# Dispatch phase: LayerNorm inverse root moved to GpSimd, top-2 weights from Tanh, residual and normalise run two groups ahead

A Trainium2 kernel in raw Bass, reviewed for correctness before it was run.

## The reference

~~~python
import numpy as np
import jax
import jax.numpy as jnp
def _softmax(x, axis=-1):
    return jax.nn.softmax(x, axis=axis)
def _gelu(x):
    return jax.nn.gelu(x, approximate=True)
def _silu(x):
    return jax.nn.silu(x)
def _sigmoid(x):
    return jax.nn.sigmoid(x)
def _layernorm(x, axis=-1, eps=1e-05):
    m = jnp.mean(x, axis=axis, keepdims=True)
    v = jnp.var(x, axis=axis, keepdims=True)
    return (x - m) / jnp.sqrt(v + eps)
def _scatter_add(tgt, idx, src, axis=0):
    return tgt.at[idx].add(src)
def _segment_sum(src, seg, n):
    return jax.ops.segment_sum(src, seg, n)
kernel_name = 'mk_seq_postln_d1_jaxref_r8_d7ed37'
def setup_inputs(seed: int=0):
    np.random.seed(seed)
    _w = jnp.asarray
    def _L0_attn_setup():
        import jax, jax.numpy as jnp
        from jax import lax
        import numpy as np
        D_MODEL = 128
        K = 32
        K_Q = 4
        N_ANCHOR = 4
        N_DECAY = K - N_ANCHOR
        M = 8
        KS = 4
        H = D_MODEL // K
        N_REP = K // K_Q
        DIM_K = D_MODEL
        DIM_DECAY = K
        DIM_Q = K_Q * H * M * 2
        TOTAL = DIM_K + DIM_DECAY + DIM_Q
        B, L = (2, 256)
        key = jax.random.key(seed)
        ks = jax.random.split(key, 8)
        x = jax.random.normal(ks[0], (B, L, D_MODEL), jnp.float32)
        W_in = jax.random.normal(ks[1], (D_MODEL, TOTAL), jnp.float32) * D_MODEL ** (-0.5)
        conv_k = jax.random.normal(ks[2], (KS, 1, DIM_K + DIM_DECAY), jnp.float32) * 0.3
        grid = np.linspace(-np.pi / 3, np.pi / 3, M)
        theta = jnp.asarray(np.tile(grid.reshape(1, 1, 1, 1, M), (1, 1, K, H, 1)), jnp.float32)
        decay_slopes = jnp.log(jnp.exp(jnp.asarray(np.geomspace(0.001, 0.1, N_DECAY), jnp.float32)) - 1.0)
        anchor_slopes = jnp.log(jnp.exp(jnp.asarray(np.geomspace(0.01, 0.1, N_ANCHOR), jnp.float32)) - 1.0)
        score_scale = jnp.ones((K,), jnp.float32)
        lim = float(np.sqrt(6.0 / (H + H)))
        W_re = jax.random.uniform(ks[3], (H, H), jnp.float32, -lim, lim)
        W_im = jax.random.uniform(ks[4], (H, H), jnp.float32, -lim, lim)
        norm_scale = jnp.ones((2 * H,), jnp.float32)
        W_out = jax.random.normal(ks[5], (D_MODEL, D_MODEL), jnp.float32) * D_MODEL ** (-0.5)
        return dict(x=x, W_in=W_in, conv_k=conv_k, theta=theta, decay_slopes=decay_slopes, anchor_slopes=anchor_slopes, score_scale=score_scale, W_re=W_re, W_im=W_im, norm_scale=norm_scale, W_out=W_out)
    _L0_attn_in = _L0_attn_setup()
    def _L0_ffn_setup():
        import jax, jax.numpy as jnp
        import numpy as np
        TOP_K = 2
        def _mlp(x, w_fc, w_proj):
            return jnp.square(jax.nn.relu(x @ w_fc.T)) @ w_proj.T
        key = jax.random.key(seed)
        ks = jax.random.split(key, 6)
        B, S, D, E = (4, 256, 128, 8)
        d_ff = 4 * D
        x = jax.random.normal(ks[0], (B, S, D), dtype=jnp.float32)
        router_w = jax.random.normal(ks[1], (E, D), dtype=jnp.float32) * 0.02
        w_fc = jax.random.normal(ks[2], (E, d_ff, D), dtype=jnp.float32) * 0.02
        w_proj = jax.random.normal(ks[3], (E, D, d_ff), dtype=jnp.float32) * 0.02
        shared_fc = jax.random.normal(ks[4], (d_ff, D), dtype=jnp.float32) * 0.02
        shared_proj = jax.random.normal(ks[5], (D, d_ff), dtype=jnp.float32) * 0.02
        return {'x': x, 'router_w': router_w, 'w_fc': w_fc, 'w_proj': w_proj, 'shared_fc': shared_fc, 'shared_proj': shared_proj}
    _L0_ffn_in = _L0_ffn_setup()
    _d = {'L0_attn_x': _L0_attn_in['x'], 'L0_attn_W_in': _L0_attn_in['W_in'], 'L0_attn_conv_k': _L0_attn_in['conv_k'], 'L0_attn_theta': _L0_attn_in['theta'], 'L0_attn_decay_slopes': _L0_attn_in['decay_slopes'], 'L0_attn_anchor_slopes': _L0_attn_in['anchor_slopes'], 'L0_attn_score_scale': _L0_attn_in['score_scale'], 'L0_attn_W_re': _L0_attn_in['W_re'], 'L0_attn_W_im': _L0_attn_in['W_im'], 'L0_attn_norm_scale': _L0_attn_in['norm_scale'], 'L0_attn_W_out': _L0_attn_in['W_out'], 'L0_ffn_router_w': _L0_ffn_in['router_w'], 'L0_ffn_w_fc': _L0_ffn_in['w_fc'], 'L0_ffn_w_proj': _L0_ffn_in['w_proj'], 'L0_ffn_shared_fc': _L0_ffn_in['shared_fc'], 'L0_ffn_shared_proj': _L0_ffn_in['shared_proj']}
    _x0 = _d['L0_attn_x']
    _d['L0_attn_x'] = jax.random.normal(jax.random.fold_in(jax.random.key(seed), 1), (4, 1024, 128), dtype=_x0.dtype)
    del _x0
    return _d
def reference(L0_attn_x, L0_attn_W_in, L0_attn_conv_k, L0_attn_theta, L0_attn_decay_slopes, L0_attn_anchor_slopes, L0_attn_score_scale, L0_attn_W_re, L0_attn_W_im, L0_attn_norm_scale, L0_attn_W_out, L0_ffn_router_w, L0_ffn_w_fc, L0_ffn_w_proj, L0_ffn_shared_fc, L0_ffn_shared_proj):
    def _L0_attn_ref(x, W_in, conv_k, theta, decay_slopes, anchor_slopes, score_scale, W_re, W_im, norm_scale, W_out):
        import jax, jax.numpy as jnp
        from jax import lax
        import numpy as np
        D_MODEL = 128
        K = 32
        K_Q = 4
        N_ANCHOR = 4
        N_DECAY = K - N_ANCHOR
        M = 8
        KS = 4
        H = D_MODEL // K
        N_REP = K // K_Q
        DIM_K = D_MODEL
        DIM_DECAY = K
        DIM_Q = K_Q * H * M * 2
        TOTAL = DIM_K + DIM_DECAY + DIM_Q
        B, L = (2, 256)
        b, l, _ = x.shape
        z = x @ W_in
        z_mem = z[..., :DIM_K + DIM_DECAY]
        q_raw = z[..., DIM_K + DIM_DECAY:]
        zp = jnp.pad(z_mem, ((0, 0), (KS - 1, 0), (0, 0)))
        z_mem = lax.conv_general_dilated(zp, conv_k, window_strides=(1,), padding='VALID', dimension_numbers=('NWC', 'WIO', 'NWC'), feature_group_count=DIM_K + DIM_DECAY)
        k_val = z_mem[..., :DIM_K].reshape(b, l, K, H)
        s_raw = z_mem[..., -K:].reshape(b, l, K, 1)
        q = q_raw.reshape(b, l, K_Q, H, M, 2)
        q_re, q_im = (q[..., 0], q[..., 1])
        pos = jnp.arange(l, dtype=jnp.float32)
        slopes_d = jax.nn.softplus(decay_slopes).reshape(1, 1, N_DECAY, 1)
        dist = jnp.maximum(jnp.float32(l - 1) - pos, 0.0)
        lw_d = -slopes_d * dist[None, :, None, None]
        slopes_a = jax.nn.softplus(anchor_slopes).reshape(1, 1, N_ANCHOR, 1)
        lw_a = -slopes_a * pos[None, :, None, None]
        log_tw = jnp.concatenate([lw_d, lw_a], axis=2)
        log_p = jnp.clip(score_scale[None, None, :, None] * s_raw, -20.0, 20.0)
        p_w = jnp.exp(log_p + log_tw)
        phi = k_val[..., None] * theta
        re_k = jnp.cos(phi)
        im_k = jnp.sin(phi)
        den = jnp.cumsum(p_w[..., 0], axis=1)
        pwb = p_w[..., None]
        num_re = jnp.cumsum(pwb * re_k, axis=1)
        num_im = jnp.cumsum(pwb * im_k, axis=1)
        inv = lax.rsqrt(jnp.maximum(den, 0.0001))
        inv = (inv * inv)[..., None, None]
        s_re = (num_re * inv).reshape(b, l, K_Q, N_REP, H, M)
        s_im = (num_im * inv).reshape(b, l, K_Q, N_REP, H, M)
        qr = q_re.reshape(b, l, K_Q, 1, H, M)
        qi = q_im.reshape(b, l, K_Q, 1, H, M)
        out_re = jnp.sum(s_re * qr + s_im * qi, axis=-1).reshape(b, l, K, H)
        out_im = jnp.sum(s_im * qr - s_re * qi, axis=-1).reshape(b, l, K, H)
        y_re = out_re * norm_scale[:H] * jnp.diagonal(W_re)
        y_im = out_im * norm_scale[H:] * jnp.diagonal(W_im)
        y = jax.nn.silu((y_re + y_im).reshape(b, l, DIM_K))
        return y @ W_out
    def _L0_ffn_ref(x, router_w, w_fc, w_proj, shared_fc, shared_proj):
        import jax, jax.numpy as jnp
        import numpy as np
        TOP_K = 2
        def _mlp(x, w_fc, w_proj):
            return jnp.square(jax.nn.relu(x @ w_fc.T)) @ w_proj.T
        B, S, D = x.shape
        E = router_w.shape[0]
        T = B * S
        flat = x.reshape(T, D)
        logits = flat @ router_w.T
        probs = jax.nn.softmax(logits.astype(jnp.float32), axis=-1)
        topk_p, topk_i = jax.lax.top_k(probs, TOP_K)
        topk_w = (topk_p / jnp.maximum(topk_p.sum(-1, keepdims=True), 1e-09)).astype(flat.dtype)
        combine = jnp.zeros((T, E), dtype=flat.dtype)
        combine = combine.at[jnp.arange(T)[:, None], topk_i].add(topk_w)
        out = jnp.zeros_like(flat)
        for e in range(E):
            out = out + _mlp(flat, w_fc[e], w_proj[e]) * combine[:, e:e + 1]
        out = out + _mlp(flat, shared_fc, shared_proj)
        return out.reshape(B, S, D)
    x = L0_attn_x
    x = _layernorm(x + _L0_attn_ref(x, L0_attn_W_in, L0_attn_conv_k, L0_attn_theta, L0_attn_decay_slopes, L0_attn_anchor_slopes, L0_attn_score_scale, L0_attn_W_re, L0_attn_W_im, L0_attn_norm_scale, L0_attn_W_out), axis=-1)
    x = _layernorm(x + _L0_ffn_ref(x, L0_ffn_router_w, L0_ffn_w_fc, L0_ffn_w_proj, L0_ffn_shared_fc, L0_ffn_shared_proj), axis=-1)
    return x
_drawn_inputs = setup_inputs
def setup_inputs(seed=0):
    import zlib
    import numpy as np
    out = dict(_drawn_inputs(seed))
    spreads = {'L0_attn_score_scale': (1.0, 0.6), 'L0_attn_norm_scale': (1.0, 0.2)}
    factors = {'L0_attn_anchor_slopes': 35.712,
     'L0_ffn_router_w': 3.247,
     'L0_ffn_w_fc': 3.095,
     'L0_ffn_w_proj': 2.816}
    for name, (base, spread) in spreads.items():
        noise = np.random.default_rng([zlib.crc32(name.encode()), seed]).standard_normal(out[name].shape)
        drawn = base * np.exp(spread * noise) if base else spread * noise
        out[name] = jnp.asarray(drawn.astype(out[name].dtype))
    for name, factor in factors.items():
        out[name] = (out[name] * factor).astype(out[name].dtype)
    return out
~~~

## The kernel before

This version passed the check below.

Parts that the change does not touch are left out, as marked.

~~~python
from contextlib import ExitStack
import concourse.bass as bass
from concourse import mybir
ALU = mybir.AluOpType
ACT = mybir.ActivationFunctionType
AX = mybir.AxisListType
F32 = mybir.dt.float32
F32R = mybir.dt.float32r
I32 = mybir.dt.int32
U32 = mybir.dt.uint32
P = 128
D = 128
B, L = 4, 1024
TPB = L // P
NT = B * TPB
K, H, M, KQ = 32, 4, 8, 4
REP = K // KQ
KH = K * H
HM = H * M
NF = KH * M
TAPS = 4
HALO = TAPS - 1
E, FF = 8, 512
FC = FF // P
NE = E + 1
GT = 4
BLANK = 4
KG = 64
GK = KH // KG
U = 4
NG = NT // GT
NTOK = B * L
SG = NG // 2
NCONST = 22 + GK * M + KG + TAPS * KH
ROWS = 256
TILES = (2 * NTOK + E * (ROWS - 1)) // ROWS
REGION = NTOK
TABLE = E * REGION + E * ROWS
RW = D + 2
NOWHERE = 1 << 20
ROUND = 12582912.0
TURN = 6.283185
HALF_PI = 1.5707963267948966
EPS = 1e-5
def build(nc, x, x_T, w_mem, w_query, consts, dist, tabs, W_out, router_T, w_up, w_down, out):
    ctx = ExitStack()
    def sb(name, shape, dt=F32):
        return ctx.enter_context(nc.sbuf_tensor(name, shape, dt))
    with ctx:
# ... lines 50 to 56 left out
        table = nc.dram_tensor("table_scratch", (TABLE, RW), F32, kind="Internal").ap()
        pick_dram = nc.dram_tensor("pick_scratch", (2 * NTOK, D), F32, kind="Internal").ap()
# ... lines 59 to 61 left out
def memory(nc, x_T, w_mem, w_query, consts_d, dist_d, tabs, W_out, router_T, x,
           x_tok, y_all, ident, tri, rows, w_out, routerT, table):
    with ExitStack() as c:
        def sb(name, shape, dt=F32):
            return c.enter_context(nc.sbuf_tensor("memory_" + name, shape, dt))
        def ps(name, shape):
            return c.enter_context(nc.psum_tensor("memory_" + name, shape, F32))
        def sem(name):
            return c.enter_context(nc.semaphore("memory_" + name))
        QK = KQ * HM
# ... lines 72 to 156 left out
        HL = L // 2
        FILLS = TABLE // (P * BLANK)
        CHUNKS = ((0, 256), (256, 512), (512, 1024))
# ... lines 160 to 162 left out
        INVERT = {4: 0, 8: 1, 12: 2, 16: 3, 20: 4, 24: 5, 28: 6, 30: 7}
# ... lines 164 to 196 left out
        def _(act):
# ... lines 198 to 202 left out
            def exp_p(n):
                act.wait_ge(lp_ready, n + 1)
                a, e = CHUNKS[n]
                nc.scalar.activation(pT[:, a:e], lp[:, a:e], ACT.Exp).then_inc(p_exp, 1)
            def keep_p(n):
                act.wait_ge(p_turned, n + 1)
# ... lines 209 to 223 left out
            def rounding(i):
                act.wait_ge(ph_done, i + 1)
                if i >= U:
                    act.wait_ge(sum_done, 2 * (i - U) + 2)
                nc.scalar.activation(feat[:, i % U, 0], ph[:], ACT.Copy, bias=ROUND).then_inc(rnd_done, 1)
            def sine(i):
                act.wait_ge(frac_done, i + 1)
# ... lines 231 to 243 left out
            act.wait_ge(soft_in, 1)
            nc.scalar.activation(sp[:, 1:2], sp[:, 0:1], ACT.Exp).then_inc(soft_exp, 1)
            act.wait_ge(th_made, 1)
            nc.scalar.copy(thst[:, 0], th_f[:]).then_inc(th_high, 1)
# ... lines 248 to 284 left out
        @block.gpsimd
        def _(pool):
            n = [0]
            def link(ins):
                n[0] += 1
                ins.then_inc(pchain, 1)
                pool.wait_ge(pchain, n[0])
            pool.wait_ge(consts_in, 16)
            pool.wait_ge(th_scaled, 1)
            nc.gpsimd.tensor_tensor(th_f[:].rearrange("p g (k m) -> p g k m", m=M),
                                    band.unsqueeze(1).unsqueeze(3).broadcast_to([P, GK, KG, M]),
                                    theta4[:].unsqueeze(2).broadcast_to([P, GK, KG, M]), ALU.mult
                                    ).then_inc(th_made, 1)
            pool.wait_ge(th_high, 1)
            pool.wait_ge(th_made, 1)
            nc.gpsimd.tensor_tensor(thst[:, 1], th_f[:], thst[:, 0].bitcast(F32), ALU.subtract).then_inc(th_low, 1)
            pool.wait_ge(coef_done, 1)
            pool.wait_ge(wq_in, 16)
            def by_h(v):
                return v.unsqueeze(1).unsqueeze(3).broadcast_to([P, KQ, H, M])
# ... lines 305 to 310 left out
            link(nc.gpsimd.tensor_tensor(qhm(wq_t[:, 1]), im, by_h(ncoef[:, 1]), ALU.mult))
            nc.gpsimd.tensor_tensor(wq[:], wq[:], wq_t[:], ALU.add).then_inc(wq_made, 1)
            def weigh(i):
                j, b = i // B, i % B
                pool.wait_ge(feat_done, i + 1)
                pool.wait_ge(p_kept, 1 if j < 2 else 2 if j < 4 else 3)
                pv = p_tok[:, j, b, :].unsqueeze(2).broadcast_to([P, K, HM])
                for h in range(2):
# ... lines 319 to 321 left out
            def carry(i):
                b = i % B
                pool.wait_ge(wfeat_done, i + 1)
                pool.wait_ge(rows_kept, 2 * (i - B) + 2)
                nc.gpsimd.sem_inc(carry_due, 1)
                pool.dma_start(feat[0:1, i % U].rearrange("p h c -> p (h c)"), last_rows[P - 1:P, b, :],
                               accum_op=ALU.add).then_inc(carried[b], 16)
            def scale(j):
                pool.wait_ge(red_done, GT * (j + 1))
                pool.wait_ge(inverted, j + 1)
                nc.gpsimd.tensor_tensor(
                    y_all[:, GT * j:GT * j + GT, :].rearrange("p b (k h) -> p b k h", h=H),
# ... lines 334 to 341 left out
            scale(TPB - 1)
            pool.wait_ge(y_done, TPB)
        @block.tensor
        def _(pe):
# ... lines 346 to 435 left out
            for i in range(NT):
# ... lines 437 to 439 left out
                if j + 2 < TPB:
                    value(j + 2, b)
                if b % 2 == 1 and i + 1 < NT:
                    queries((i + 1) // 2)
                sums(i)
# ... lines 445 to 449 left out
        def _(dve):
# ... lines 451 to 464 left out
            dve.wait_ge(consts_in, 16)
            link(nc.vector.tensor_scalar(sp[:, 2:3], slope, -1.0, None, ALU.mult))
            nc.vector.tensor_tensor(sp[:, 0:1], slope, sp[:, 2:3], ALU.min).then_inc(soft_in, 1)
            nc.vector.tensor_scalar(theta4[:].rearrange("p g m -> p (g m)"), theta_c, 0.15915494309189535, None,
                                    ALU.mult).then_inc(th_scaled, 1)
            link(nc.vector.tensor_tensor(coef[:].rearrange("p i h -> p (i h)"), norm8, diag8, ALU.mult))
            nc.vector.tensor_scalar(ncoef[:], coef[:], -1.0, None, ALU.mult).then_inc(coef_done, 1)
            dve.wait_ge(w_arrived, 16)
            nc.vector.tensor_tensor(wconv[:], taps_row, w_in[:, 0:KH].unsqueeze(1).broadcast_to([P, TAPS, KH]),
                                    ALU.mult).then_inc(wconv_made, 1)
            dve.wait_ge(soft_exp, 1)
            ex, zt, z2, acc = sp[:, 1:2], sp[:, 3:4], sp[:, 4:5], sp[:, 5:6]
            link(nc.vector.tensor_scalar(zt, ex, 2.0, None, ALU.add))
            link(nc.vector.reciprocal(z2, zt))
            link(nc.vector.tensor_tensor(zt, z2, ex, ALU.mult))
            link(nc.vector.tensor_tensor(z2, zt, zt, ALU.mult))
# ... lines 481 to 483 left out
            link(nc.vector.tensor_scalar(acc, acc, zt, 2.0, ALU.mult, ALU.mult))
            link(nc.vector.tensor_scalar(sp[:, 6:7], slope, 0.0, None, ALU.max))
            link(nc.vector.tensor_scalar(sp[:, 7:8], acc, sp[:, 6:7], -1.0, ALU.add, ALU.mult))
            def logits(n):
                dve.wait_ge(z_kept, n + 1)
                a, e = CHUNKS[n]
                link(nc.vector.tensor_scalar(lp[:, a:e], zs[:, a:e], taps_s[:, 0:1], None, ALU.mult))
                for t in range(1, TAPS):
                    link(nc.vector.scalar_tensor_tensor(lp[:, a:e], zs[:, a + t:e + t], taps_s[:, t:t + 1],
                                                        lp[:, a:e], ALU.mult, ALU.add))
                link(nc.vector.tensor_scalar(lp[:, a:e], lp[:, a:e], score, 20.0, ALU.mult, ALU.min))
                link(nc.vector.tensor_scalar(lp[:, a:e], lp[:, a:e], -20.0, None, ALU.max))
                if n < 2:
                    dve.wait_ge(dist_in[n], 16)
# ... lines 498 to 506 left out
            def keep_den(h):
                dve.wait_ge(den_turned, h + 1)
                nc.vector.tensor_scalar(inv_den[:, 4 * h:4 * h + 4].rearrange("p j b k -> p (j b k)"), pq_v, 1e-4,
                                        None, ALU.max).then_inc(den_kept, 1)
            def invert(j):
                dve.wait_ge(den_kept, 1 + j // 4)
                v = inv_den[:, j].rearrange("p b k -> p (b k)")
                nc.vector.reciprocal(v, v).then_inc(inverted, 1)
            def k_part(j):
                dve.wait_ge(k_high, j + 1)
                for g in range(GK):
                    v, o = slice(g * KG, (g + 1) * KG), slice((1 - g) * KG, (2 - g) * KG)
                    last = nc.vector.tensor_tensor(kst[o, j % 2, g, :], pk[v, :], kst[v, j % 2, g, :].bitcast(F32),
                                                   ALU.subtract)
                last.then_inc(k_low, 1)
            def fraction(i):
                dve.wait_ge(rnd_done, i + 1)
                v = feat[:, i % U, 0]
                nc.vector.scalar_tensor_tensor(v, v, -ROUND, ph[:], ALU.add, ALU.subtract).then_inc(frac_done, 1)
            def read_out(i):
                j, b = i // B, i % B
# ... lines 528 to 538 left out
            def reduce(i):
                j, b = i // B, i % B
                dve.wait_ge(prod_done, 2 * i + 2)
                if b == 0 and j >= 2:
                    dve.wait_ge(y_done, j - 1)
                nc.vector.tensor_reduce(y_raw[:, j % 2, b, :], prod[:].rearrange("p h (c m) -> p c h m", m=M),
# ... lines 545 to 553 left out
            for i in range(NT):
                j, b = i // B, i % B
                if i + 3 < NT:
                    fraction(i + 3)
                if b == 3 and j + 2 < TPB:
                    k_part(j + 2)
                read_out(i)
# ... lines 561 to 567 left out
def mixture(nc, x_tok, y_all, ident, tri, rows, w_out, routerT, w_up, w_down, table, pick_dram, out):
    with ExitStack() as ctx:
        w1 = ctx.enter_context(nc.sbuf_tensor("w1", [P, NE, FF], F32))
        w2 = ctx.enter_context(nc.sbuf_tensor("w2", [P, NE, FC, D], F32))
        expert = ctx.enter_context(nc.sbuf_tensor("expert", [1, TILES], I32))
        start = ctx.enter_context(nc.sbuf_tensor("start", [1, TILES], I32))
# ... lines 574 to 576 left out
def dispatch(nc, x_tok, y_all, ident, tri, rows, w_out, routerT, w_up, w_down, w1, w2, expert, start, table):
    MOST = REGION // ROWS
    with ExitStack() as c:
        def sb(name, shape, dt=F32):
            return c.enter_context(nc.sbuf_tensor("dispatch_" + name, shape, dt))
        def ps(name, shape):
            return c.enter_context(nc.psum_tensor("dispatch_" + name, shape, F32))
        def sem(name):
            return c.enter_context(nc.semaphore("dispatch_" + name))
        xrow = sb("xrow", [P, 2, NT, RW])
        x1T = sb("x1T", [P, NT, P])
        syT = sb("syT", [P, 2, GT * P])
        res = sb("res", [P, GT, D])
        stats = sb("stats", [P, GT, 6])
        mv = sb("mv", [P, GT, 2])
        lnv = sb("lnv", [P, GT])
        root = sb("root", [P, GT])
        newton = sb("newton", [P, 2, GT])
        rstd = sb("rstd", [P, GT])
        eps = sb("eps", [P, 1])
        ones = sb("ones", [P, P])
        off = sb("off", [P, E])
        lg = sb("lg", [P, GT, E])
        best = sb("best", [P, GT, E])
        which = sb("which", [P, GT, E], U32)
        gap = sb("gap", [P, GT])
        ratio = sb("ratio", [P, GT])
        norm = sb("norm", [P, GT])
        hot = sb("hot", [P, 2, 2, GT, E])
        sel = sb("sel", [P, 2, GT, E])
        part = sb("part", [P, E])
        seen = sb("seen", [P, 2, E])
        base = sb("base", [P, GT, E])
        hit = sb("hit", [P, 2, GT, E])
        spot = sb("spot", [P, 2, GT])
        slot = sb("slot", [P, 2, NT], U32)
        steps = sb("steps", [P, MOST])
# ... lines 614 to 621 left out
        pb = ps("pb", [P, GT * D])
        px = ps("px", [P, GT * P])
        pl = ps("pl", [P, GT * E])
        pr = ps("pr", [P, GT * E + E])
        sph = [ps(f"sph{i}", [P, GT * P]) for i in range(2)]
        spo = ps("spo", [P, GT * D])
        shared_in = sem("shared_in")
        experts_in = sem("experts_in")
        chain = sem("chain")
        eps_set = sem("eps_set")
        ones_set = sem("ones_set")
        silu_done = sem("silu_done")
        yT_done = sem("yT_done")
        yT_kept = sem("yT_kept")
        proj_done = sem("proj_done")
        var_done = sem("var_done")
        ln_done = sem("ln_done")
        root_done = sem("root_done")
        x1_done = sem("x1_done")
        row_done = sem("row_done")
        xT_done = sem("xT_done")
        xT_kept = sem("xT_kept")
        log_done = sem("log_done")
        log_kept = sem("log_kept")
        gap_done = sem("gap_done")
        ratio_done = sem("ratio_done")
        sel_done = sem("sel_done")
        seen_done = sem("seen_done")
# ... lines 650 to 661 left out
        token = rows[:, P:P + NT]
        def group(g):
            return slice(g * GT, (g + 1) * GT)
        @block.sync
# ... lines 666 to 675 left out
        def _(pe):
            def turn_y(g):
                pe.wait_ge(silu_done, g + 1)
                if g:
                    pe.wait_ge(yT_kept, g)
                for t in range(GT):
                    last = nc.tensor.transpose(pa[:, t * P:(t + 1) * P], y_all[:, g * GT + t, :], ident[:])
                last.then_inc(yT_done, 1)
            def project(g):
                pe.wait_ge(yT_kept, g + 1)
                if g:
                    pe.wait_ge(x1_done, g)
                for t in range(GT):
                    last = nc.tensor.matmul(pb[:, t * D:(t + 1) * D], syT[:, g % 2, t * P:(t + 1) * P], w_out[:],
                                            start=True, stop=True)
                last.then_inc(proj_done, 1)
            def turn_x(g):
                pe.wait_ge(x1_done, g + 1)
                if g:
                    pe.wait_ge(xT_kept, g)
                for t in range(GT):
                    last = nc.tensor.transpose(px[:, t * P:(t + 1) * P], xrow[:, 0, g * GT + t, 0:D], ident[:])
                last.then_inc(xT_done, 1)
            def route(g):
                pe.wait_ge(xT_kept, g + 1)
                if g:
# ... lines 702 to 719 left out
            def total():
                pe.wait_ge(seen_done, NG + 1)
                nc.tensor.matmul(pr[:, GT * E:], ones[:], seen[:, NG % 2], start=True, stop=True).then_inc(total_done, 1)
            def up(g, q):
                n = g * FC + q
# ... lines 725 to 728 left out
                nc.tensor.matmul(sph[q % 2][:], w1[:, E, q * P:(q + 1) * P],
                                 x1T[:, group(g), :].rearrange("p t c -> p (t c)"), start=True, stop=True
                                 ).then_inc(up_done, 1)
            def down(g, t):
                if t == 0:
                    pe.wait_ge(hid_done, g * FC + FC)
                    if g:
                        pe.wait_ge(added, g)
                for q in range(FC):
                    last = nc.tensor.matmul(spo[:, t * D:(t + 1) * D], shid[:, g % 2, q, t * P:(t + 1) * P],
                                            w2[:, E, q, :], start=(q == 0), stop=(q == FC - 1))
                if t == GT - 1:
                    last.then_inc(down_done, 1)
            turn_y(0)
            turn_y(1)
            project(0)
            turn_x(0)
            route(0)
            pe.wait_ge(ones_set, 1)
            rank(0)
            for g in range(NG):
                more = g + 1 < NG
                if more and g:
                    turn_y(g + 1)
                up(g, 0)
                if more:
                    project(g + 1)
                up(g, 1)
                up(g, 2)
                up(g, 3)
                if more:
                    turn_x(g + 1)
                    route(g + 1)
                down(g, 0)
                down(g, 1)
                down(g, 2)
                if more:
                    rank(g + 1)
                else:
                    total()
                down(g, 3)
        @block.scalar
        def _(act):
            def silu(g):
                v = y_all[:, group(g), :]
                nc.scalar.activation(v, v, ACT.Silu).then_inc(silu_done, 1)
            def keep_y(g):
                act.wait_ge(yT_done, g + 1)
                if g >= 2:
                    act.wait_ge(proj_done, g - 1)
                nc.scalar.copy(syT[:, g % 2], pa[:]).then_inc(yT_kept, 1)
            def inverse_root(g):
                act.wait_ge(var_done, g + 1)
                nc.scalar.activation(lnv[:], mv[:, :, 1], ACT.Ln, bias=eps[:]).then_inc(ln_done, 1)
                act.wait_ge(ln_done, g + 1)
                nc.scalar.activation(root[:], lnv[:], ACT.Exp, scale=-0.5).then_inc(root_done, 1)
            def second_row(g):
                act.wait_ge(x1_done, g + 1)
                nc.scalar.copy(xrow[:, 1, group(g), 0:D], xrow[:, 0, group(g), 0:D]).then_inc(row_done, 1)
            def keep_x(g):
                act.wait_ge(xT_done, g + 1)
                nc.scalar.copy(x1T[:, group(g), :].rearrange("p t c -> p (t c)"), px[:]).then_inc(xT_kept, 1)
            def exponential(g):
                act.wait_ge(gap_done, g + 1)
                nc.scalar.activation(ratio[:], gap[:], ACT.Exp).then_inc(ratio_done, 1)
            def relu(g, q):
                n = g * FC + q
                act.wait_ge(up_done, n + 1)
                if n >= 2:
                    act.wait_ge(hid_done, n - 1)
                nc.scalar.activation(srel[:, q % 2, :], sph[q % 2][:], ACT.Relu).then_inc(rel_done, 1)
            def square(g, q):
                act.wait_ge(rel_done, g * FC + q + 1)
                if g >= 2:
                    act.wait_ge(down_done, g - 1)
                nc.scalar.activation(shid[:, g % 2, q, :], srel[:, q % 2, :], ACT.Square).then_inc(hid_done, 1)
            silu(0)
            silu(1)
            keep_y(0)
            for g in range(2, NG):
                silu(g)
            act.wait_ge(eps_set, 1)
            inverse_root(0)
            keep_y(1)
            keep_x(0)
            second_row(0)
            exponential(0)
            for g in range(NG):
                more = g + 1 < NG
                if more and g:
                    keep_y(g + 1)
                for q in range(3):
                    relu(g, q)
                    square(g, q)
                if more:
                    inverse_root(g + 1)
                relu(g, 3)
                square(g, 3)
                if more:
                    keep_x(g + 1)
                    second_row(g + 1)
                    exponential(g + 1)
        @block.gpsimd
        def _(pool):
            for g in range(NG):
                pool.wait_ge(row_done, g + 1)
                pool.wait_ge(weight_done, g + 1)
                pool.wait_ge(slot_done, g + 1)
                for n in range(g * GT, (g + 1) * GT):
                    for r in range(2):
                        nc.gpsimd.indirect_dma_start(
                            out=table, in_=xrow[:, r, n, :], in_offset=None,
                            out_offset=bass.IndirectOffsetOnAxis(ap=slot[:, r, n:n + 1], axis=0)
                        ).then_inc(sent[r], 16)
            for r in range(2):
                pool.wait_ge(sent[r], 16 * NT)
        @block.vector
        def _(dve):
            cnt = [0]
            def link(ins):
                cnt[0] += 1
                ins.then_inc(chain, 1)
                dve.wait_ge(chain, cnt[0])
            nc.vector.memset(eps[:], EPS).then_inc(eps_set, 1)
            nc.vector.memset(seen[:], 0.0).then_inc(seen_done, 1)
            nc.vector.memset(ones[:], 1.0).then_inc(ones_set, 1)
            nc.vector.tensor_scalar(off[:], iota8, float(REGION), -1.0, ALU.mult, ALU.add)
            nc.vector.tensor_scalar(steps[:], rows[:, 0:MOST], float(ROWS), None, ALU.mult)
            nc.vector.memset(tiles[:, 1], 1.0)
            for r in range(2):
                last = nc.vector.tensor_scalar(xrow[:, r, :, D:D + 1].bitcast(U32), token.unsqueeze(2), float(r * NTOK),
                                               None, ALU.add)
            link(last)
            def residual(g):
                dve.wait_ge(proj_done, g + 1)
                link(nc.vector.tensor_tensor(res[:].rearrange("p t c -> p (t c)"), pb[:],
                                             x_tok[:, group(g), :].rearrange("p t c -> p (t c)"), ALU.add))
                for t in range(GT):
                    last = nc.vector.bn_stats(stats[:, t, :], res[:, t, :])
                link(last)
                for t in range(GT):
                    last = nc.vector.bn_aggr(mv[:, t, :], stats[:, t, :])
                last.then_inc(var_done, 1)
            def normalise(g):
                dve.wait_ge(root_done, g + 1)
                link(nc.vector.scalar_tensor_tensor(newton[:, 0], mv[:, :, 1], EPS, root[:], ALU.add, ALU.mult))
                link(nc.vector.scalar_tensor_tensor(newton[:, 1], newton[:, 0], -0.5, root[:], ALU.mult, ALU.mult))
                link(nc.vector.scalar_tensor_tensor(rstd[:], newton[:, 1], 1.5, root[:], ALU.add, ALU.mult))
                for t in range(GT):
                    last = nc.vector.tensor_scalar(xrow[:, 0, g * GT + t, 0:D], res[:, t, :], mv[:, t, 0:1],
                                                   rstd[:, t:t + 1], ALU.subtract, ALU.mult)
                last.then_inc(x1_done, 1)
            def choose(g):
                dve.wait_ge(log_done, g + 1)
                nc.vector.tensor_copy(lg[:].rearrange("p t e -> p (t e)"), pl[:]).then_inc(log_kept, 1)
                dve.wait_ge(log_kept, g + 1)
                for t in range(GT):
                    last = nc.vector.max(best[:, t, :], lg[:, t, :])
                link(last)
                nc.vector.tensor_tensor(gap[:], best[:, :, 1], best[:, :, 0], ALU.subtract).then_inc(gap_done, 1)
                for t in range(GT):
                    last = nc.vector.max_index(which[:, t, :], best[:, t, :], lg[:, t, :])
                link(last)
                hv = hot[:, g % 2]
                link(nc.vector.tensor_tensor(hv, iota8.unsqueeze(1).unsqueeze(1).broadcast_to([P, 2, GT, E]),
                                             which[:, :, 0:2].rearrange("p t r -> p r t").unsqueeze(3)
                                             .broadcast_to([P, 2, GT, E]), ALU.is_equal))
                nc.vector.tensor_tensor(sel[:, g % 2], hv[:, 0], hv[:, 1], ALU.add).then_inc(sel_done, 1)
            def count(g):
# ... lines 898 to 900 left out
            def place(g):
                dve.wait_ge(rank_done, g + 1)
                link(nc.vector.tensor_tensor(base[:], pr[:, 0:GT * E].rearrange("p (t e) -> p t e", e=E),
                                             off[:].unsqueeze(1).broadcast_to([P, GT, E]), ALU.add))
                link(nc.vector.tensor_tensor(hit[:], base[:].unsqueeze(1).broadcast_to([P, 2, GT, E]), hot[:, g % 2],
                                             ALU.mult))
                link(nc.vector.tensor_reduce(spot[:], hit[:], AX.X, ALU.add))
                nc.vector.tensor_copy(slot[:, :, group(g)], spot[:]).then_inc(slot_done, 1)
            def weigh(g):
                dve.wait_ge(ratio_done, g + 1)
                link(nc.vector.tensor_scalar(norm[:], ratio[:], 1.0, None, ALU.add))
                link(nc.vector.reciprocal(norm[:], norm[:]))
                nc.vector.tensor_copy(xrow[:, 0, group(g), D + 1], norm[:])
                nc.vector.tensor_tensor(xrow[:, 1, group(g), D + 1], ratio[:], norm[:], ALU.mult
                                        ).then_inc(weight_done, 1)
            def add_shared(g):
                dve.wait_ge(down_done, g + 1)
                nc.vector.tensor_tensor(y_all[:, group(g), :], spo[:].rearrange("p (t c) -> p t c", c=D),
                                        xrow[:, 0, group(g), 0:D], ALU.add).then_inc(added, 1)
            def table_of_tiles():
                dve.wait_ge(total_done, 1)
                link(nc.vector.tensor_tensor(fills[:], pr[:, GT * E:].unsqueeze(2).broadcast_to([P, E, MOST]),
                                             steps[:].unsqueeze(1).broadcast_to([P, E, MOST]), ALU.is_gt))
# ... lines 924 to 929 left out
                                             ALU.mult))
                link(nc.vector.tensor_reduce(skipped[:], past[:], AX.X, ALU.add))
                nc.vector.tensor_scalar(expert[:], owner[0:1, :], float(E - 1), None, ALU.min)
                link(nc.vector.tensor_tensor(skipped[:], rows[:, 0:TILES], skipped[:], ALU.subtract))
                link(nc.vector.tensor_scalar(skipped[:], skipped[:], float(ROWS), None, ALU.mult))
                link(nc.vector.scalar_tensor_tensor(start[:], owner[0:1, :], float(REGION), skipped[0:1, :], ALU.mult,
                                                    ALU.add))
            residual(0)
            normalise(0)
            choose(0)
            place(0)
            weigh(0)
            count(0)
            for g in range(NG):
                if g + 1 < NG:
                    residual(g + 1)
                    normalise(g + 1)
                    choose(g + 1)
                    place(g + 1)
                    weigh(g + 1)
                    count(g + 1)
                else:
                    table_of_tiles()
                add_shared(g)
def routed(nc, ident, w1, w2, expert, start, table, pick_dram):
    HALVES = ROWS // P
    U = 4
    with ExitStack() as c:
        def sb(name, shape, dt=F32):
            return c.enter_context(nc.sbuf_tensor("routed_" + name, shape, dt))
        def ps(name, shape):
            return c.enter_context(nc.psum_tensor("routed_" + name, shape, F32))
        def sem(name):
            return c.enter_context(nc.semaphore("routed_" + name))
# ... lines 964 to 995 left out
        def _(sp):
# ... lines 997 to 1009 left out
            for u in range(U):
                sp.wait_ge(loaded[u], 16 * len(range(u, TILES, U)))
        @block.gpsimd
        def _(pool):
            def body(t, u):
                pool.wait_ge(kept, t + 1)
                for h in range(HALVES):
                    nc.gpsimd.indirect_dma_start(
                        out=pick_dram, in_=ob[:, u, h, :], in_offset=None,
                        out_offset=bass.IndirectOffsetOnAxis(ap=xg[:, u, h, D:D + 1].bitcast(U32), axis=0),
                        bounds_check=2 * NTOK - 1, oob_is_err=False).then_inc(scattered[u], 16)
            tiles(lambda: None, body)
            for u in range(U):
                pool.wait_ge(scattered[u], 16 * HALVES * len(range(u, TILES, U)))
        @block.tensor
        def _(pe):
# ... lines 1026 to 1032 left out
            def up(t, u):
# ... lines 1034 to 1036 left out
                for q in range(FC):
                    if q % 2 == 0 and not early(t, 2):
                        pe.wait_ge(rel_done, 2 * (t - 2) + q // 2 + 1)
                    last = nc.tensor.matmul(ph[s][:, q * ROWS:(q + 1) * ROWS], w1c[:, u, q * P:(q + 1) * P], xs[:, s, :],
                                            start=True, stop=True)
                    if q % 2:
                        last.then_inc(up_done, 1)
            def down(t, u):
                s = u % 2
                pe.wait_ge(hid_done, 2 * t + 2)
# ... lines 1047 to 1058 left out
            def body(t, u):
                if not beyond(t, 1):
                    up(t + 1, (u + 1) % U)
                if not beyond(t, 2):
                    turn(t + 2, (u + 2) % U)
                down(t, u)
            tiles(front, body)
        @block.scalar
        def _(act):
            def keep_x(t, u):
                act.wait_ge(turned, t + 1)
                if not early(t, 2):
# ... lines 1071 to 1080 left out
            def squared(t, u):
                s = u % 2
                for h in range(2):
                    o = h * 2 * ROWS
                    act.wait_ge(rel_done, 2 * t + h + 1)
                    if h == 0 and not early(t, 2):
                        act.wait_ge(down_done, t - 1)
                    nc.scalar.activation(hid[:, s, o:o + 2 * ROWS], rel[:, h, :], ACT.Square).then_inc(hid_done, 1)
            def front():
                keep_x(0, 0)
                keep_x(1, 1)
                rectified(0, 0)
                squared(0, 0)
            def body(t, u):
                if not beyond(t, 1):
                    rectified(t + 1, (u + 1) % U)
                if not beyond(t, 2):
                    keep_x(t + 2, (u + 2) % U)
                if not beyond(t, 1):
                    squared(t + 1, (u + 1) % U)
            tiles(front, body)
        @block.vector
        def _(dve):
# ... lines 1104 to 1113 left out
            def body(t, u):
# ... lines 1115 to 1119 left out
                for h in range(HALVES):
                    last = nc.vector.tensor_scalar(ob[:, u, h, :], po[:, h * D:(h + 1) * D], xg[:, u, h, D + 1:D + 2],
                                                   None, ALU.mult)
                last.then_inc(kept, 1)
            tiles(front, body)
def finish(nc, y_all, pick_dram, out):
    with ExitStack() as c:
        def sb(name, shape, dt=F32):
            return c.enter_context(nc.sbuf_tensor("finish_" + name, shape, dt))
        def sem(name):
            return c.enter_context(nc.semaphore("finish_" + name))
# ... lines 1131 to 1154 left out
        def _(sp):
# ... lines 1156 to 1169 left out
            for i in range(2):
                sp.wait_ge(stored[i], 16 * NG // 2)
        @block.gpsimd
        def _(pool):
            for g in range(NG):
                pool.wait_ge(picked[g], 32)
                if g >= 2:
                    pool.wait_ge(res_done, g - 1)
                nc.gpsimd.tensor_tensor(both[:, g % 2], pick[:, 0, g * GT:(g + 1) * GT, :],
                                        pick[:, 1, g * GT:(g + 1) * GT, :], ALU.add).then_inc(both_done, 1)
        @block.scalar
        def _(act):
            act.wait_ge(eps_set, 1)
            for g in range(NG):
                s = g % 2
                act.wait_ge(var_done, g + 1)
                nc.scalar.activation(std[:, s], mv[:, s, :, 1], ACT.Sqrt, bias=eps[:]).then_inc(std_done, 1)
                act.wait_ge(shift_done, g + 1)
                if g >= 2:
# ... lines 1189 to 1194 left out
        def _(dve):
            nc.vector.memset(eps[:], EPS).then_inc(eps_set, 1)
            def add(g):
                s = g % 2
# ... lines 1199 to 1204 left out
            def measure(g):
# ... lines 1206 to 1211 left out
                for t in range(GT):
                    last = nc.vector.bn_aggr(mv[:, s, t, :], stats[:, s, t, :])
                last.then_inc(var_done, 1)
            def invert(g):
                s = g % 2
                dve.wait_ge(std_done, g + 1)
                nc.vector.reciprocal(rstd[:, s], std[:, s]).then_inc(rstd_done, 1)
                dve.wait_ge(rstd_done, g + 1)
                nc.vector.scalar_tensor_tensor(shift[:, s], mv[:, s, :, 0], -1.0, rstd[:, s], ALU.mult, ALU.mult
# ... lines 1221 to 1224 left out
                nc.vector.tensor_scalar(xo[:, s, t, :], res[:, s, t, :], mv[:, s, t, 0:1], rstd[:, s, t:t + 1],
                                        ALU.subtract, ALU.mult).then_inc(xo_part, 1)
            add(0)
            measure(0)
# ... lines 1229 to 1234 left out
def kernel(**inputs):
# ... lines 1236 to 1246 left out
    consts[:, 0] = np.tile(np.concatenate([flat("decay_slopes"), flat("anchor_slopes")]), B)
    consts[:, 1] = np.tile(flat("score_scale"), B)
    consts[:, 2:6] = np.tile(conv[:, KH:KH + K].T, (B, 1))
# ... lines 1250 to 1252 left out
    consts[:, 22:38] = np.tile(flat("theta").reshape(GK, KG, M).transpose(1, 0, 2).reshape(KG, GK * M), (2, 1))
    consts[:, 38:102] = np.tile(np.eye(KG), (2, 1))
# ... lines 1255 to 1277 left out
    args = [nc.dram_tensor(n, a.shape, mb.dt.float32, kind="ExternalInput").ap() for n, a in arrays.items()]
    out = nc.dram_tensor("out", (B, L, D), mb.dt.float32, kind="ExternalOutput").ap()
# ... lines 1280 to 1283 left out
~~~

## The change

The change removes Ln and Exp from ScalarE in the dispatch phase. The inverse root becomes a GpSimd `pow` refined by the existing Newton step, and the two routing weights become 0.5 ± 0.5·tanh(gap/2). It also deepens the software pipeline: projection, residual and normalise of group g+2 start while group g is in the shared MLP, so `pb` is released by `var_done` instead of `x1_done`. PE, ACT, Pool and DVE program orders are rearranged to match.

~~~diff
--- before.py
+++ after.py
@@ -588,21 +588,20 @@
         syT = sb("syT", [P, 2, GT * P])
         res = sb("res", [P, GT, D])
         stats = sb("stats", [P, GT, 6])
         mv = sb("mv", [P, GT, 2])
-        lnv = sb("lnv", [P, GT])
+        var = sb("var", [P, GT])
+        minus_half = sb("minus_half", [P, GT])
         root = sb("root", [P, GT])
         newton = sb("newton", [P, 2, GT])
         rstd = sb("rstd", [P, GT])
-        eps = sb("eps", [P, 1])
         ones = sb("ones", [P, P])
         off = sb("off", [P, E])
         lg = sb("lg", [P, GT, E])
         best = sb("best", [P, GT, E])
         which = sb("which", [P, GT, E], U32)
         gap = sb("gap", [P, GT])
         ratio = sb("ratio", [P, GT])
-        norm = sb("norm", [P, GT])
         hot = sb("hot", [P, 2, 2, GT, E])
         sel = sb("sel", [P, 2, GT, E])
         part = sb("part", [P, E])
         seen = sb("seen", [P, 2, E])
@@ -627,16 +626,14 @@
         spo = ps("spo", [P, GT * D])
         shared_in = sem("shared_in")
         experts_in = sem("experts_in")
         chain = sem("chain")
-        eps_set = sem("eps_set")
         ones_set = sem("ones_set")
         silu_done = sem("silu_done")
         yT_done = sem("yT_done")
         yT_kept = sem("yT_kept")
         proj_done = sem("proj_done")
         var_done = sem("var_done")
-        ln_done = sem("ln_done")
         root_done = sem("root_done")
         x1_done = sem("x1_done")
         row_done = sem("row_done")
         xT_done = sem("xT_done")
@@ -683,9 +680,9 @@
                 last.then_inc(yT_done, 1)
             def project(g):
                 pe.wait_ge(yT_kept, g + 1)
                 if g:
-                    pe.wait_ge(x1_done, g)
+                    pe.wait_ge(var_done, g)
                 for t in range(GT):
                     last = nc.tensor.matmul(pb[:, t * D:(t + 1) * D], syT[:, g % 2, t * P:(t + 1) * P], w_out[:],
                                             start=True, stop=True)
                 last.then_inc(proj_done, 1)
@@ -741,33 +738,32 @@
                     last.then_inc(down_done, 1)
             turn_y(0)
             turn_y(1)
             project(0)
+            project(1)
             turn_x(0)
             route(0)
             pe.wait_ge(ones_set, 1)
             rank(0)
             for g in range(NG):
-                more = g + 1 < NG
-                if more and g:
-                    turn_y(g + 1)
+                if g + 2 < NG:
+                    turn_y(g + 2)
+                if g + 1 < NG:
+                    turn_x(g + 1)
                 up(g, 0)
-                if more:
-                    project(g + 1)
+                if g + 2 < NG:
+                    project(g + 2)
+                if g + 1 < NG:
+                    route(g + 1)
                 up(g, 1)
                 up(g, 2)
                 up(g, 3)
-                if more:
-                    turn_x(g + 1)
-                    route(g + 1)
-                down(g, 0)
-                down(g, 1)
-                down(g, 2)
-                if more:
+                if g + 1 < NG:
                     rank(g + 1)
                 else:
                     total()
-                down(g, 3)
+                for t in range(GT):
+                    down(g, t)
         @block.scalar
         def _(act):
             def silu(g):
                 v = y_all[:, group(g), :]
@@ -776,22 +772,17 @@
                 act.wait_ge(yT_done, g + 1)
                 if g >= 2:
                     act.wait_ge(proj_done, g - 1)
                 nc.scalar.copy(syT[:, g % 2], pa[:]).then_inc(yT_kept, 1)
-            def inverse_root(g):
-                act.wait_ge(var_done, g + 1)
-                nc.scalar.activation(lnv[:], mv[:, :, 1], ACT.Ln, bias=eps[:]).then_inc(ln_done, 1)
-                act.wait_ge(ln_done, g + 1)
-                nc.scalar.activation(root[:], lnv[:], ACT.Exp, scale=-0.5).then_inc(root_done, 1)
             def second_row(g):
                 act.wait_ge(x1_done, g + 1)
                 nc.scalar.copy(xrow[:, 1, group(g), 0:D], xrow[:, 0, group(g), 0:D]).then_inc(row_done, 1)
             def keep_x(g):
                 act.wait_ge(xT_done, g + 1)
                 nc.scalar.copy(x1T[:, group(g), :].rearrange("p t c -> p (t c)"), px[:]).then_inc(xT_kept, 1)
-            def exponential(g):
+            def slope(g):
                 act.wait_ge(gap_done, g + 1)
-                nc.scalar.activation(ratio[:], gap[:], ACT.Exp).then_inc(ratio_done, 1)
+                nc.scalar.activation(ratio[:], gap[:], ACT.Tanh, scale=0.5).then_inc(ratio_done, 1)
             def relu(g, q):
                 n = g * FC + q
                 act.wait_ge(up_done, n + 1)
                 if n >= 2:
@@ -804,38 +795,46 @@
                 nc.scalar.activation(shid[:, g % 2, q, :], srel[:, q % 2, :], ACT.Square).then_inc(hid_done, 1)
             silu(0)
             silu(1)
             keep_y(0)
+            keep_y(1)
             for g in range(2, NG):
                 silu(g)
-            act.wait_ge(eps_set, 1)
-            inverse_root(0)
-            keep_y(1)
             keep_x(0)
             second_row(0)
-            exponential(0)
+            slope(0)
+            second_row(1)
             for g in range(NG):
-                more = g + 1 < NG
-                if more and g:
-                    keep_y(g + 1)
-                for q in range(3):
-                    relu(g, q)
-                    square(g, q)
-                if more:
-                    inverse_root(g + 1)
+                if g + 2 < NG:
+                    keep_y(g + 2)
+                if g + 1 < NG:
+                    keep_x(g + 1)
+                relu(g, 0)
+                square(g, 0)
+                relu(g, 1)
+                square(g, 1)
+                if g + 1 < NG:
+                    slope(g + 1)
+                relu(g, 2)
+                square(g, 2)
                 relu(g, 3)
                 square(g, 3)
-                if more:
-                    keep_x(g + 1)
-                    second_row(g + 1)
-                    exponential(g + 1)
+                if g + 2 < NG:
+                    second_row(g + 2)
         @block.gpsimd
         def _(pool):
+            def inverse_root(g):
+                pool.wait_ge(var_done, g + 1)
+                nc.gpsimd.tensor_tensor(root[:], var[:], minus_half[:], ALU.pow).then_inc(root_done, 1)
+            inverse_root(0)
+            inverse_root(1)
             for g in range(NG):
                 pool.wait_ge(row_done, g + 1)
                 pool.wait_ge(weight_done, g + 1)
                 pool.wait_ge(slot_done, g + 1)
                 for n in range(g * GT, (g + 1) * GT):
+                    if n == g * GT + 2 and g + 2 < NG:
+                        inverse_root(g + 2)
                     for r in range(2):
                         nc.gpsimd.indirect_dma_start(
                             out=table, in_=xrow[:, r, n, :], in_offset=None,
                             out_offset=bass.IndirectOffsetOnAxis(ap=slot[:, r, n:n + 1], axis=0)
@@ -848,9 +847,9 @@
             def link(ins):
                 cnt[0] += 1
                 ins.then_inc(chain, 1)
                 dve.wait_ge(chain, cnt[0])
-            nc.vector.memset(eps[:], EPS).then_inc(eps_set, 1)
+            nc.vector.memset(minus_half[:], -0.5)
             nc.vector.memset(seen[:], 0.0).then_inc(seen_done, 1)
             nc.vector.memset(ones[:], 1.0).then_inc(ones_set, 1)
             nc.vector.tensor_scalar(off[:], iota8, float(REGION), -1.0, ALU.mult, ALU.add)
             nc.vector.tensor_scalar(steps[:], rows[:, 0:MOST], float(ROWS), None, ALU.mult)
@@ -867,12 +866,14 @@
                     last = nc.vector.bn_stats(stats[:, t, :], res[:, t, :])
                 link(last)
                 for t in range(GT):
                     last = nc.vector.bn_aggr(mv[:, t, :], stats[:, t, :])
-                last.then_inc(var_done, 1)
+                link(last)
+                nc.vector.tensor_scalar(var[:], mv[:, :, 1], EPS, None, ALU.add).then_inc(var_done, 1)
             def normalise(g):
                 dve.wait_ge(root_done, g + 1)
-                link(nc.vector.scalar_tensor_tensor(newton[:, 0], mv[:, :, 1], EPS, root[:], ALU.add, ALU.mult))
+                dve.wait_ge(var_done, g + 1)
+                link(nc.vector.tensor_tensor(newton[:, 0], var[:], root[:], ALU.mult))
                 link(nc.vector.scalar_tensor_tensor(newton[:, 1], newton[:, 0], -0.5, root[:], ALU.mult, ALU.mult))
                 link(nc.vector.scalar_tensor_tensor(rstd[:], newton[:, 1], 1.5, root[:], ALU.add, ALU.mult))
                 for t in range(GT):
                     last = nc.vector.tensor_scalar(xrow[:, 0, g * GT + t, 0:D], res[:, t, :], mv[:, t, 0:1],
@@ -884,9 +885,9 @@
                 dve.wait_ge(log_kept, g + 1)
                 for t in range(GT):
                     last = nc.vector.max(best[:, t, :], lg[:, t, :])
                 link(last)
-                nc.vector.tensor_tensor(gap[:], best[:, :, 1], best[:, :, 0], ALU.subtract).then_inc(gap_done, 1)
+                nc.vector.tensor_tensor(gap[:], best[:, :, 0], best[:, :, 1], ALU.subtract).then_inc(gap_done, 1)
                 for t in range(GT):
                     last = nc.vector.max_index(which[:, t, :], best[:, t, :], lg[:, t, :])
                 link(last)
                 hv = hot[:, g % 2]
@@ -907,12 +908,10 @@
                 link(nc.vector.tensor_reduce(spot[:], hit[:], AX.X, ALU.add))
                 nc.vector.tensor_copy(slot[:, :, group(g)], spot[:]).then_inc(slot_done, 1)
             def weigh(g):
                 dve.wait_ge(ratio_done, g + 1)
-                link(nc.vector.tensor_scalar(norm[:], ratio[:], 1.0, None, ALU.add))
-                link(nc.vector.reciprocal(norm[:], norm[:]))
-                nc.vector.tensor_copy(xrow[:, 0, group(g), D + 1], norm[:])
-                nc.vector.tensor_tensor(xrow[:, 1, group(g), D + 1], ratio[:], norm[:], ALU.mult
+                nc.vector.tensor_scalar(xrow[:, 0, group(g), D + 1], ratio[:], 0.5, 0.5, ALU.mult, ALU.add)
+                nc.vector.tensor_scalar(xrow[:, 1, group(g), D + 1], ratio[:], -0.5, 0.5, ALU.mult, ALU.add
                                         ).then_inc(weight_done, 1)
             def add_shared(g):
                 dve.wait_ge(down_done, g + 1)
                 nc.vector.tensor_tensor(y_all[:, group(g), :], spo[:].rearrange("p (t c) -> p t c", c=D),
@@ -935,17 +934,22 @@
                 link(nc.vector.scalar_tensor_tensor(start[:], owner[0:1, :], float(REGION), skipped[0:1, :], ALU.mult,
                                                     ALU.add))
             residual(0)
             normalise(0)
+            residual(1)
             choose(0)
+            normalise(1)
             place(0)
             weigh(0)
             count(0)
             for g in range(NG):
+                if g + 2 < NG:
+                    residual(g + 2)
                 if g + 1 < NG:
-                    residual(g + 1)
-                    normalise(g + 1)
                     choose(g + 1)
+                if g + 2 < NG:
+                    normalise(g + 2)
+                if g + 1 < NG:
                     place(g + 1)
                     weigh(g + 1)
                     count(g + 1)
                 else:
~~~

## The check

The check is the build for the chip, then a run in the instruction-level simulator with its race detector on. The run must end, and the outputs must be finite and agree with the reference within bounds. The ways it can end:

A. it passes
B. a data race: two accesses to the same memory (SBUF, PSUM or DRAM) that nothing orders, a PSUM bank conflict among them
C. a semaphore race: a wait that different increments can meet, or an increment or clear that is not ordered with a wait and can change what the wait sees
D. deadlock or hang: instructions wait on each other for ever, whether the build finds the cycle, the simulator stops, or the run times out
E. NaN or inf turns up in an output or on the way
F. wrong values: finite, but they differ from the reference by more than the check allows
G. a read of memory that was never written or still holds another tile's data, or an access out of bounds
H. the build refuses the kernel: no space, an operand or instruction that the hardware rules do not allow, or a check of the builder such as low-precision accumulation
I. the chip stops the program with an error

## The review, before the run

NG = 8 groups, GT = 4. The single-buffered tensors `res`, `mv`, `var`, `root`, `gap` and `ratio` carry the risk, because two groups now overlap.

**`var` and `root` (DVE and Pool).** `inverse_root(g)` waits `var_done >= g+1` and increments `root_done`. `normalise(g)` waits `root_done >= g+1`, and in every DVE order it precedes `residual(g+1)`. So Pool has read `var` before it is rewritten. `var_done` g+2 also comes after the linked Newton ops that read `root`, so Pool's next write of `root` is ordered. The DVE read-after-write on `var` is closed by `dve.wait_ge(var_done, g + 1)`, and the one on `mv` by the new `link(last)`. `minus_half` is set long before `var_done` on the same engine.

**`pb`.** `project(g)` waits `var_done >= g`. The only reader of `pb` is the first, linked op of `residual(g-1)`. Safe.

**`pa`, `syT`, `px`.**
- `turn_y(g+2)` waits `yT_kept >= g+2`.
- `keep_y(g+2)` waits `proj_done >= g+1`, so `project(g)` has left `syT[:, g % 2]`.
- `turn_x` waits `xT_kept`.

**`pl` and `pr`.** `choose(g)` precedes `normalise(g+1)`, so `x1_done` g+2 already covers the `pl` read. `rank(g+1)` needs `sel_done` g+2, and `choose(g+1)` follows `place(g)`. `route(g+1)` may now overlap `place(g)`, which matters only if `pl` and `pr` share a bank. The eight PSUM tensors, six of them a full bank, fit one bank each. `total()` waits `seen_done` 9, after `place(7)`.

**`gap` and `ratio`.** `weigh(g)` waits `ratio_done` g+1 before `choose(g+1)` rewrites `gap`. `slope(g+1)` waits `gap_done` g+2, after `weigh(g)` read `ratio`.

**`res`, the least trusted place.** `residual(1)` now follows `normalise(0)` directly. Its first op overwrites `res` while the four `tensor_scalar` ops before it read `res`. The wait between them, `proj_done >= 2`, follows only from `yT_kept` and `var_done` 1, not from `x1_done`. This write-after-read therefore rests on VectorE program order. The Trainium skill's VectorE page measures same-engine read-after-write as unsafe, but VectorE is a strict FIFO and a later op's writes trail an earlier op's reads. A detector that credits no program order would report it. Later trips have links from `place` in between. The `mv` rewrite sits behind the linked `res` write.

**Deadlock, trip 0.**
- PE `turn_y(2)` needs `yT_kept` 2; `turn_x(1)` needs `x1_done` 2, which `normalise(1)` gives before `place(0)`.
- `project(2)` needs ACT `keep_y(2)`, which is first in ACT's trip.
- `route(1)` leads to `choose(1)`, then `slope(1)`, while `up(0,3)` needs only early relus.
- Pool reaches `inverse_root(2)` after `weight_done` 1 and `slot_done` 1, both earlier in DVE order than `residual(2)`.
- `second_row(2)` waits `x1_done` 3, which needs Pool group 0, whose `row_done` 1 is already given.

In general, Pool group g needs `weigh(g)` and `second_row(g)`, both issued before `normalise(g+2)`. At g = 6 and 7 the guards drop matching calls on all engines. `total()` precedes `down(7)`, and `count(7)` precedes the wait on it.

**Counts.** `var_done`, `root_done`, `x1_done`, `row_done` and `proj_done` each get 8 increments, each from one engine.

**MLP buffers.** The `srel`, `shid` and `spo` waits are unchanged, and `up(g,0)` still follows `route(g)`.

**Numerics.** With gap = l0 − l1, p0/(p0+p1) = sigmoid(gap) = 0.5 + 0.5·tanh(gap/2), and the second weight is its complement. `var` is at least EPS, so `pow` is finite, and Newton corrects small error.

**Build.** GpSimd `tensor_tensor` with `pow` is new here. Its operands are plain SBUF fp32 [128, 4]. The removed names `eps`, `lnv` and `norm` have no remaining visible use.

Chances: A 0.62, B 0.24, C 0.01, D 0.03, E 0.01, F 0.03, G 0.01, H 0.04, I 0.01.

Forecast: A.

## The result

The version failed with a data race.

~~~text
RaceCondition: Single-core race (core 0)
WRITE(dispatch_res) without proper synchronization with prior op READ(dispatch_res) which is DVE instruction #226, but this WRITE is only synchronized with DVE instructions through #225.
Prior Instruction I-3119 : DVE TensorScalarPtr wait:S[dispatch_chain]>=7 out=[dt.float32@dispatch_xrow_set:[[8320, 128], [1, 128]]] in=[dt.float32@dispatch_res_set:[[512, 128], [1, 128]], dt.float32@dispatch_mv_set:[[8, 128], [1, 1]], dt.float32@dispatch_rstd_set:[[4, 128], [1, 1]]] op0=AluOpType.subtract reverse0=False op1=AluOpType.mult reverse1=False apply_transpose=False is_tensor_scalar_addr=False is_scalar_tensor_tensor=False is_tensor_tensor_scan=False negate_second_output=False 
Current Instruction I-3124 : DVE TensorTensor wait:S[dispatch_proj_done]>=2 out=[dt.float32@dispatch_res_set:[[512, 128], [1, 512]]] in=[dt.float32@dispatch_pb_set:[[512, 128], [1, 512]], dt.float32@x_tok_set+512:[[4096, 128], [1, 512]]] op=AluOpType.add  update:S[dispatch_chain]++1
~~~

## The repair

A later version passed the same check. Against the failing version:

~~~diff
--- before.py
+++ after.py
@@ -854,18 +854,20 @@
             nc.vector.tensor_scalar(off[:], iota8, float(REGION), -1.0, ALU.mult, ALU.add)
             nc.vector.tensor_scalar(steps[:], rows[:, 0:MOST], float(ROWS), None, ALU.mult)
             nc.vector.memset(tiles[:, 1], 1.0)
             for r in range(2):
                 last = nc.vector.tensor_scalar(xrow[:, r, :, D:D + 1].bitcast(U32), token.unsqueeze(2), float(r * NTOK),
                                                None, ALU.add)
             link(last)
             def residual(g):
                 dve.wait_ge(proj_done, g + 1)
+                if g:
+                    dve.wait_ge(x1_done, g)
                 link(nc.vector.tensor_tensor(res[:].rearrange("p t c -> p (t c)"), pb[:],
                                              x_tok[:, group(g), :].rearrange("p t c -> p (t c)"), ALU.add))
                 for t in range(GT):
                     last = nc.vector.bn_stats(stats[:, t, :], res[:, t, :])
                 link(last)
                 for t in range(GT):
                     last = nc.vector.bn_aggr(mv[:, t, :], stats[:, t, :])
                 link(last)
                 nc.vector.tensor_scalar(var[:], mv[:, :, 1], EPS, None, ALU.add).then_inc(var_done, 1)
~~~

## Why

The fault is a write-after-read on `res`, both sides on VectorE, in the prologue. The DVE program now runs `normalise(0)` and then `residual(1)` with nothing between them.

`normalise(0)` ends in four `nc.vector.tensor_scalar(xrow[:, 0, g * GT + t, 0:D], res[:, t, :], ...)`. None of them is linked, and only the last increments `x1_done`. `residual(1)` begins with `dve.wait_ge(proj_done, g + 1)` and then overwrites all of `res` with the sum of `pb` and `x_tok`.

The chain count places both instructions.
- The set-up `link(last)` is 1.
- `residual(0)` links its add (2), the last `bn_stats` (3) and the last `bn_aggr` (4).
- `normalise(0)` links `newton[:, 0]` (5), `newton[:, 1]` (6) and `rstd` (7).

The prior instruction waits `S[dispatch_chain]>=7` and reads `res`, `mv` and `rstd` at offset 0. That is the t = 0 `tensor_scalar` of `normalise(0)`. The current instruction waits `S[dispatch_proj_done]>=2` and reads `x_tok_set+512`. With GT·D = 512 this is group 1, so it is the first op of `residual(1)`.

"Synchronized with DVE instructions through #225" fits this count. The last completion VectorE itself waited for is chain 7, the `rstd` op. The t = 0 reader is the next instruction, #226.

The remaining wait, `proj_done >= 2`, gives no later order. `project(1)` waits for `yT_kept` 2 and `pe.wait_ge(var_done, g)` with g = 1. The first `var_done` increment is the end of `residual(0)`, before `normalise(0)` starts. So `project(1)` can finish before any of the four reads of `res`.

Two edits together removed the order:
- Before, `project` waited `pe.wait_ge(x1_done, g)`, so `proj_done` g+1 implied that `normalise(g-1)` had finished. That wait protected `res` as well as `pb`. Replacing it with `var_done` is right for `pb` alone.
- Before, `residual(1)` also came after `choose(0)`, `place(0)` and `weigh(0)`, whose linked ops follow the reads. Now it comes directly after the reads.

In the loop, `place(g+1)` with its links lies between `normalise(g+2)` and `residual(g+3)`. Likewise `place(0)` lies between `normalise(1)` and `residual(2)`. By the code, only `residual(1)` is exposed, so the flaw is one prologue trip.

The repair adds `if g:` and `dve.wait_ge(x1_done, g)` to `residual`. For g = 1 it waits for the increment carried by the t = 3 `tensor_scalar`, the last of the four in program order. VectorE therefore writes `res` only after that completion. This is a real order between reader and writer, so it cures the race. It cannot deadlock, because `normalise(g-1)` stands before `residual(g)` in the same program. On later trips the wait is redundant.

The wait is the whole difference between the failing and the passing version. The GpSimd `pow`, the Tanh weights, the removed semaphores, the new PE, ACT and Pool orders and the `var_done` wait in `project` all stayed, and that version passed.

A `dve.wait_ge(x1_done, g + 1)` after the last `tensor_scalar` of `normalise` should also close the race (not run). Restoring `x1_done` in `project` should too, at the cost of the overlap of `project(1)` with `normalise(0)` (not run); in the loop `turn_x(g+1)` stands before `project(g+2)` on PE and already waits for the same count. The evidence does not show that wrong values were ever produced.

## On a chip

Nothing shown settles it. The Trainium skill's VectorE and tensor-engine pages describe a strict FIFO engine and measure stale data only for same-engine read-after-write, not for a later write overtaking an earlier read. In this code order harm looks unlikely, but neither a page nor a run establishes that it cannot occur.

## The review in hindsight

The review found the exact place and chose another letter. Under "`res`, the least trusted place" it says that `residual(1)` follows `normalise(0)` directly, that `proj_done >= 2` follows only from `yT_kept` and `var_done` 1, not from `x1_done`, and that "A detector that credits no program order would report it." All of that fits what the tool reported.

The step that went wrong is "but VectorE is a strict FIFO and a later op's writes trail an earlier op's reads". That argues about the hardware, while the check includes a race detector. The forecast of A assumed, without a line of code, that the detector grants program order for a write after a read, though 0.24 stayed on B.

The kernel itself pointed the other way. In `relu`, ScalarE waits `act.wait_ge(hid_done, n - 1)` before rewriting `srel[:, q % 2, :]`. That `hid_done` is incremented by `square` on the same engine, which reads `srel`. It is a same-engine write-after-read guarded by a semaphore in the version that passed. The old `pe.wait_ge(x1_done, g)` in `project` also covered `res`. The review saw that this cover was gone, so the miss lies in the verdict, not in the search.

The finding that later trips are covered by `place`, and that `mv` sits behind the linked `res` write, holds by the code. The repair waits for `x1_done` on every trip from g = 1, so its pass does not test that finding separately.

## What to carry to other kernels

When a wait is replaced by an earlier one, list every buffer the old wait ordered through other engines, not only the one it was written for. When an op is moved up in its own engine's program, check that a completion wait still separates it from earlier reads of what it overwrites. In this run the race detector did not accept VectorE's program order for a write after a read. Check the prologue apart from the steady loop, since links that protect the loop trips may be missing there.
